# A change to a kernel

A Trainium2 kernel in raw Bass for eight cores. Each change is traced through the code before it is run; then its result is given, and at the end why.

## The inputs

From the reference program:

~~~python
kernel_name = 'mk_rec_standalone_d1_rec_r8_54cc5c'
~~~

The reference program's inputs, by name, type and shape, before any split over the cores:

~~~text
r_emb: float32 [2048, 320]
L0_rec_bn_weight: float32 [320]
L0_rec_bn_bias: float32 [320]
L0_rec_bn_mean: float32 [320]
L0_rec_bn_var: float32 [320]
L0_rec_se_w1: float32 [5, 40]
L0_rec_se_w2: float32 [40, 5]
L0_rec_w_bl: float32 [8, 8]
L0_rec_d_w1: float32 [1024, 12480]
L0_rec_d_b1: float32 [1024]
L0_rec_d_w2: float32 [512, 1024]
L0_rec_d_b2: float32 [512]
L0_rec_d_w3: float32 [1, 512]
L0_rec_d_b3: float32 [1]
~~~

## The kernel

This version passes the check below. Parts that the changes do not touch are left out, as marked.

~~~python
import concourse.bass as bass
from concourse import mybir
CORES = 8
BATCH, FIELDS, EMB = 2048, 40, 8
ROWS = FIELDS * EMB
HID1, HID2, RED = 1024, 512, 5
BN_EPS = 1e-5
P = 128
HALF = P // 2
NB = BATCH // CORES
BTILES = NB // P
BANK = 512
HALVES = HID1 // BANK
GROUP = HALF // EMB
PHASES = 2
ROT = GROUP
KT2 = HID1 // P
PER_BANK = BANK // P
PARTS = 2
LOW_ROW = 32
B2_STEP = 86
BLOCKS = [(0, 1), (2, 3), (4, 4), (1, 3), (3, 2)]
NATURAL = 3
LEFT = [(0, 1), (0, 2), (3, 2), (2, 3)]
SHIFTED = 3
LEFT_RUNS = [(1, 1, 0, 1), (0, 0, 0, 2), (1, 2, 1, 2), (0, 3, 2, 1)]
SPLIT_ROTATION = (0, 1)
CROSS = [(0, 1), (0, 2), (0, 4), (1, 3), (2, 2)]
CROSS_IN_PLACE = [(0, 1), (0, 2), (0, 4), (1, 3), (3, 2)]
def within_tiles():
    mine = [[("step", dl, ((ph, g), (ph, g + 1))) for dl in (1, 2, 3) for g in (0, 2)] + [("four", ph)]
            for ph in range(PHASES)]
    mixed = [("rest",)] + [("step", dl, ((0, 4), (1, 4))) for dl in (1, 2, 3)]
    return [mine[0], mixed + mine[1]]
def feature_tiles():
    tiles = []
    for ph, within in enumerate(within_tiles()):
        for c in range(ROT):
            tiles += [("cross", ph, c, j, blk) for j, blk in (CROSS if c else CROSS_IN_PLACE)]
            share = -(-len(within) // (ROT - c)) if c or ph else 0
            tiles += within[:share]
            within = within[share:]
    return tiles
TILES = feature_tiles()
NT = len(TILES)
BN_COLS, WBL_COLS, MASK_COLS, SE1_COLS = 4 * len(BLOCKS), EMB, P, NATURAL * RED
HEAD = BN_COLS + WBL_COLS + MASK_COLS + SE1_COLS
WARM_UP = 8
FIRST, SECOND, THIRD, STACK = 0, 32, 64, 96
W_RAW = 6
W_RING = 4
P_RING = 4
LEFT_RING = 4
WITHIN_RING = 6
SPLIT = 3
W2_STEP = 76
W2_ROTATION = 6
BN_ORDER = [0, 1, 2, 4, 3]
T_ORDER = [1, 0, 2]
SQUEEZE_AT, EXCITE_AT = 4, 8
def build():
    f32, f32r = mybir.dt.float32, mybir.dt.float32r
    ALU, ACT = mybir.AluOpType, mybir.ActivationFunctionType
    from contextlib import ExitStack
    nc = bass.Bass("TRN2", target_bir_lowering=False)
    def arg(name, shape):
        return nc.dram_tensor(name, shape, f32, kind="ExternalInput").ap()
    x_rows = arg("x_rows", (P, len(BLOCKS), NB))
    head_rows = arg("head_rows", (P, HEAD))
    identity = arg("identity", (P, P))
    se2_cols = arg("se2_cols", (RED, NATURAL * P))
    w1 = arg("w1", (NT, P, HID1))
# ... lines 73 to 77 left out
    out = nc.dram_tensor("out", (BTILES, P, 1), f32, kind="ExternalOutput").ap()
    ctx = ExitStack()
    def sb(name, shape, dt=f32):
        return ctx.enter_context(nc.sbuf_tensor(name, shape, dt))
    def sem(name):
        return ctx.enter_context(nc.semaphore(name))
    wraw = sb("wraw", [P, W_RAW, HID1])
    whi = sb("whi", [P, W_RING, HID1], f32r)
    wlo = sb("wlo", [P, W_RING, HID1], f32r)
    praw = sb("praw", [P, P_RING, NB])
    phi = sb("phi", [P, P_RING, NB], f32r)
    plo = sb("plo", [P, P_RING, NB], f32r)
    v_tab = sb("v_tab", [P, PHASES, len(BLOCKS), NB])
    t_tab = sb("t_tab", [P, PHASES, NATURAL, NB])
    t_twice = sb("t_twice", [P, PHASES, 2, 2, NB])
    left = sb("left", [P, LEFT_RING, SHIFTED, NB])
# ... lines 94 to 104 left out
    head = sb("head", [P, HEAD])
    bn = head[:, 0:BN_COLS].rearrange("p (k n) -> p k n", k=len(BLOCKS))
    wbl = head[:, BN_COLS:BN_COLS + WBL_COLS]
    mask = head[:, BN_COLS + WBL_COLS:HEAD - SE1_COLS]
    se1 = head[:, HEAD - SE1_COLS:HEAD].rearrange("p (k r) -> p k r", k=NATURAL)
    bn_work = sb("bn_work", [P, 6, len(BLOCKS)])
    diag = sb("diag", [P, P])
    idle = sb("idle", [P, BANK], mybir.dt.bfloat16)
    ident = sb("ident", [P, P])
# ... lines 114 to 119 left out
    ones = sb("ones", [P, P], f32r)
    b2_parts = sb("b2_parts", [P, HID2 // PARTS], f32r)
    b2_round = sb("b2_round", [P, HID2 // PARTS], f32r)
    warm = sb("warm", [1, 2])
    bank = ctx.enter_context(nc.psum_tensor("bank", [P, 8, BANK], f32))
    def h1_bank(bt, half):
        return bank[:, HALVES * bt + half, :]
    SMALL = HALVES * BTILES
    SQUEEZE = SMALL + NATURAL
    def turned_bank(half):
        return bank[:, SMALL + half, :]
    def h2_bank(bt, part):
        return h1_bank(0, 0) if bt and part else bank[:, SMALL + HALVES + bt, :]
    y_bank = h1_bank(0, 1)
    def last_columns(bt, part):
        return bt == BTILES - 1 and part == PARTS - 1
    def h2_row(bt):
        return wraw[:, bt, 0:HID2]
    head_in, se_in, ident_in, tail_in, w2_in = (sem(n) for n in ("head_in", "se_in", "ident_in", "tail_in", "w2_in"))
    x_in = [sem(f"x_in{part}") for part in range(2)]
    warm_set, idle_set = sem("warm_set"), sem("idle_set")
    bn_step, bn_root, centred, scaled, diag_ready = (sem(n) for n in ("bn_step", "bn_root", "centred", "scaled", "diag_ready"))
    v_ready = [sem(f"v_ready{blk}") for blk in range(len(BLOCKS))]
    t_psum, t_ready = sem("t_psum"), sem("t_ready")
# ... lines 144 to 147 left out
    left_in = [sem(f"left_in{s}") for s in range(LEFT_RING)]
    within_in = [sem(f"within_in{s}") for s in range(WITHIN_RING)]
    w_in = [sem(f"w_in{s}") for s in range(W_RAW)]
    w_first = sem("w_first")
    products, p_hi, p_lo = sem("products"), sem("p_hi"), sem("p_lo")
    w_hi, w_lo = sem("w_hi"), sem("w_lo")
    tile_done = sem("tile_done")
# ... lines 155 to 158 left out
    b2_cleared, b2_hi, b2_lo = sem("b2_cleared"), sem("b2_hi"), sem("b2_lo")
# ... lines 160 to 166 left out
    rotations = sorted(crosses)
    shifted = [r for r in rotations if r[1]]
    def left_dmas(ph, c):
        return 8 if (ph, c) == SPLIT_ROTATION else 4
    def within_dmas(tile):
        return 4 if tile[0] == "rest" else 8
    def left_slot(ph, c):
        return shifted.index((ph, c)) % LEFT_RING
    def left_count(ph, c):
        at = shifted.index((ph, c))
        return 16 * sum(left_dmas(*r) for r in shifted[at % LEFT_RING:at + 1:LEFT_RING])
    def within_slot(n):
        return withins.index(n) % WITHIN_RING
    def within_count(n):
        at = withins.index(n)
        return 16 * sum(within_dmas(TILES[m]) for m in withins[at % WITHIN_RING:at + 1:WITHIN_RING])
    def rows_of(n):
        return HALF if TILES[n][0] == "rest" else P
    def operands(n):
        tile, rows = TILES[n], rows_of(n)
        if tile[0] == "cross":
            _, ph, c, j, blk = tile
            if n == 0:
                t = bank[:, SMALL, 0:NB]
            elif c == 0:
                t = t_tab[:, ph, 0 if j == 0 else 1, :]
            else:
                t = left[:, left_slot(ph, c), j, :]
            return t, v_tab[:, ph, blk, :]
        return within[0:rows, within_slot(n), 0, :], within[0:rows, within_slot(n), 1, :]
    def group_rows(tab, ph, g, r0, rows):
        p0 = g % 2 * HALF + r0
        return tab[p0:p0 + rows, ph, g // 2, :]
    with ctx, nc.Block() as block:
        @block.sync
        def _(sp):
            def load_right():
                for blk in range(NATURAL, len(BLOCKS)):
                    for h, g in enumerate(BLOCKS[blk]):
                        sp.dma_start(v_tab[h * HALF:(h + 1) * HALF, 1, blk, :],
                                     group_rows(v_tab, 1, g, 0, HALF)).then_inc(right_in, 16)
            def load_twice(ph):
                for copy in range(2):
                    for odd in range(2):
                        sp.dma_start(t_twice[copy * HALF:(copy + 1) * HALF, ph, :, odd, :],
                                     t_tab[odd * HALF:(odd + 1) * HALF, ph, 0:2, :]).then_inc(twice_in[ph], 16)
            def load_left(ph, c):
                slot, signal = left_slot(ph, c), left_in[left_slot(ph, c)]
                at = shifted.index((ph, c))
                if at >= LEFT_RING:
                    sp.wait_ge(products, crosses[shifted[at - LEFT_RING]][-1] + 1)
                for h, g, j, n in sorted(LEFT_RUNS, key=lambda run: run[1] < 2):
                    if (ph, c) == SPLIT_ROTATION:
                        sp.wait_ge(t_ready, T_ORDER.index(g // 2) + 1)
                        runs = [(0, group_rows(t_tab, ph, g, c * EMB, HALF - c * EMB)),
                                (HALF - c * EMB, group_rows(t_tab, ph, g, 0, c * EMB))]
                    else:
                        runs = [(0, t_twice[c * EMB:c * EMB + HALF, ph, g // 2, g % 2, :])]
                    for r0, src in runs:
                        rows = src.shape[0]
                        dst = left[h * HALF + r0:h * HALF + r0 + rows, slot, j:j + n, :]
                        sp.dma_start(dst, src.unsqueeze(1).to_broadcast([rows, n, NB])).then_inc(signal, 16)
            def load_within(n):
                slot, at, tile = within_slot(n), withins.index(n), TILES[n]
                signal = within_in[slot]
                if at >= WITHIN_RING:
                    sp.wait_ge(products, withins[at - WITHIN_RING] + 1)
                def move(side, p0, rows, ph, g, r0):
                    sp.dma_start(within[p0:p0 + rows, slot, side, :],
                                 group_rows((t_tab, v_tab)[side], ph, g, r0, rows)).then_inc(signal, 16)
                if tile[0] == "step":
                    straight = HALF - EMB * tile[1]
# ... lines 239 to 245 left out
                    for q, (ph, g) in enumerate(quarters):
                        move(0, q * HALF // 2, HALF // 2, ph, g, 0)
                        move(1, q * HALF // 2, HALF // 2, ph, g, HALF // 2)
            sp.dma_start(head[:], head_rows).then_inc(head_in, 16)
            sp.dma_start(wraw[:, 0, :], w1[0]).then_inc(w_first, 16)
            sp.dma_start(v_tab[:, 0, 2:, :], x_rows[:, 2:, :]).then_inc(x_in[1], 16)
            sp.dma_start(se2[:], se2_cols).then_inc(se_in, 16)
            load_left(0, 1)
            load_twice(0)
            sp.wait_ge(t_ready, NATURAL)
            sp.wait_ge(v_ready[0], 1)
            sp.wait_ge(v_ready[1], 1)
            sp.wait_ge(v_ready[2], 1)
            load_within(withins[0])
            sp.wait_ge(twice_in[0], 64)
            load_left(0, 2)
            for n, tile in enumerate(TILES):
# ... lines 263 to 265 left out
                elif crosses[tile[1], tile[2]][0] == n:
                    _, ph, c, _, _ = tile
                    if (ph, c) == (1, 1):
                        sp.wait_ge(twice_in[1], 64)
                    if c and (ph, c) > (0, 2):
                        load_left(ph, c)
                    at = rotations.index((ph, c))
                    if (ph, c) == (0, ROT - 2):
                        sp.wait_ge(gated, 2 * NATURAL)
                        load_right()
                        load_twice(1)
                    if (ph, c) == (1, 0):
                        sp.dma_start(ident[:], identity).then_inc(ident_in, 16)
                        sp.dma_start(b1s[:], b1.to_broadcast([P, HID1])).then_inc(tail_in, 16)
                        sp.dma_start(b2s[:], b2.to_broadcast([P, HID2])).then_inc(tail_in, 16)
                        sp.dma_start(w3s[:], w3.to_broadcast([P, HID2])).then_inc(tail_in, 16)
                        sp.dma_start(b3s[:], b3.to_broadcast([P, 1])).then_inc(tail_in, 16)
                    if W2_ROTATION <= at < W2_ROTATION + KT2:
                        k = at - W2_ROTATION
                        sp.dma_start(w2raw[:, k, :], w2[:, k, :]).then_inc(w2_in, 16)
            sp.wait_ge(y_ready, 1)
            sp.dma_start(out.rearrange("b p o -> b (p o)"), y_row[:]).then_inc(out_done, 16)
            sp.wait_ge(out_done, 16)
        @block.gpsimd
        def _(pool):
            nc.gpsimd.memset(ones[:].bitcast(f32), 1.0).then_inc(b2_cleared, 1)
            nc.gpsimd.memset(b2_parts[:].bitcast(f32), 0.0).then_inc(b2_cleared, 1)
            for n in range(1, NT):
                ahead = min(W_RAW, 3 + n // 4)
                if 1 <= n <= 2:
                    pool.wait_ge(x_in[n - 1], 16)
                if n >= ahead:
                    pool.wait_ge(w_lo, n - ahead + 1)
                pool.dma_start(wraw[:, n % W_RAW, :], w1[n]).then_inc(w_in[n % W_RAW], 16)
        @block.scalar
        def _(act):
            def round_w(n):
                if n == 0:
                    act.wait_ge(w_first, 16)
                else:
                    act.wait_ge(w_in[n % W_RAW], 16 * (n // W_RAW + (n % W_RAW > 0)))
                if n >= W_RING:
                    act.wait_ge(tile_done, n - W_RING + 1)
                nc.scalar.activation(whi[:, n % W_RING, :], wraw[:, n % W_RAW, :], ACT.Copy).then_inc(w_hi, 1)
            def round_feature(n):
                act.wait_ge(products, n + 1)
                if n >= P_RING:
                    act.wait_ge(tile_done, n - P_RING + 1)
                rows = rows_of(n)
                nc.scalar.activation(phi[0:rows, n % P_RING, :], praw[0:rows, n % P_RING, :], ACT.Copy).then_inc(p_hi, 1)
            def copy_t(blk):
                act.wait_ge(t_psum, blk + 1)
                nc.scalar.activation(t_tab[:, 0, blk, :], bank[:, SMALL + blk, 0:NB], ACT.Copy).then_inc(t_ready, 1)
            def normalize(blk):
                act.wait_ge(centred, BN_ORDER.index(blk) + 1)
                act.wait_ge(scaled, 1)
                x = v_tab[:, 0, blk, :]
                nc.scalar.activation(x, x, ACT.Identity, scale=bn_work[:, 5, blk:blk + 1],
                                     bias=bn[:, blk, 1:2]).then_inc(v_ready[blk], 1)
            act.dma_start(v_tab[:, 0, 0:2, :], x_rows[:, 0:2, :]).then_inc(x_in[0], 16)
            act.wait_ge(warm_set, 1)
            nc.scalar.activation(warm[:, 1:2], warm[:, 0:1], ACT.Sqrt)
            act.wait_ge(bn_step, 1)
            nc.scalar.activation(bn_work[:, 1, :], bn_work[:, 0, :], ACT.Sqrt).then_inc(bn_root, 1)
            round_w(0)
            copy_t(1)
            normalize(2)
            act.wait_ge(products, 1)
            copy_t(0)
            round_w(1)
            normalize(4)
            round_feature(1)
            copy_t(2)
            normalize(3)
            for n in range(2, NT):
                round_w(n)
                round_feature(n)
                if n == SQUEEZE_AT + 1:
                    act.wait_ge(parts_cleared, 2)
                    act.wait_ge(se_in, 16)
                    for at in (FIRST, SECOND):
                        nc.scalar.activation(se2_parts[at:at + RED, :], se2[:], ACT.Copy).then_inc(squeeze_hi, 1)
                    act.wait_ge(squeeze_done, 1)
                    for at in (FIRST, THIRD):
                        nc.scalar.activation(squeezed_parts[at:at + RED, :], squeezed[:], ACT.Copy).then_inc(squeeze_hi, 1)
                if n == W2_STEP - 1:
                    nc.scalar.activation(warm[:, 1:2], warm[:, 0:1], ACT.Sigmoid)
                if 0 <= n - W2_STEP < KT2:
                    k = n - W2_STEP
                    if k == 0:
                        act.wait_ge(w2_in, 16 * KT2)
                    nc.scalar.activation(w2hi[:, k, :], w2raw[:, k, :], ACT.Copy).then_inc(w2_hi, 1)
                if n == B2_STEP:
                    act.wait_ge(tail_in, 64)
                    act.wait_ge(b2_cleared, 2)
                    for row, dst in ((0, b2_parts), (LOW_ROW, b2_round)):
                        nc.scalar.activation(dst[row:row + 1, :], b2s[row:row + 1, HID2 - HID2 // PARTS:], ACT.Copy).then_inc(b2_hi, 1)
            for bt in range(BTILES):
                for half in range(HALVES):
                    act.wait_ge(h1_turned, HALVES * bt + half + 1)
                    nc.scalar.activation(h1hi[:, bt, half, :], turned_bank(half), ACT.Relu).then_inc(h1_hi, 1)
            act.wait_ge(tail_in, 64)
            act.wait_ge(y_turned, 1)
            nc.scalar.activation(y_row[:], y_bank[0:BTILES, 0:P], ACT.Sigmoid, bias=b3s[0:BTILES, :]).then_inc(y_ready, 1)
        @block.vector
        def _(dve):
            def product(n):
                tile, rows = TILES[n], rows_of(n)
                if tile[0] == "cross":
                    _, ph, c, j, blk = tile
                    if n == 0:
                        dve.wait_ge(t_psum, 1)
                    elif c == 0:
                        if ph == 0:
                            dve.wait_ge(t_ready, 2)
                    else:
                        dve.wait_ge(left_in[left_slot(ph, c)], left_count(ph, c))
                    if ph == 0:
                        dve.wait_ge(v_ready[blk], 1)
                    elif blk >= NATURAL:
                        dve.wait_ge(right_in, 64)
                else:
                    dve.wait_ge(within_in[within_slot(n)], within_count(n))
                if n >= P_RING:
                    dve.wait_ge(p_lo, n - P_RING + 1)
                if tile[0] == "cross" and tile[2] == 0 and tile[3] == 1:
                    if ph == 0:
                        dve.wait_ge(v_ready[len(BLOCKS) - 1], 1)
                    for h in range(2):
                        last = nc.vector.tensor_tensor(praw[h * HALF:(h + 1) * HALF, n % P_RING, :], t_tab[0:HALF, ph, h, :],
                                                       v_tab[0:HALF, ph, NATURAL + h, :], ALU.mult)
                    last.then_inc(products, 1)
                    return
                a, b = operands(n)
                nc.vector.tensor_tensor(praw[0:rows, n % P_RING, :], a, b, ALU.mult).then_inc(products, 1)
            def split_w(n):
                dve.wait_ge(w_hi, n + 1)
                nc.vector.tensor_tensor(wlo[:, n % W_RING, :], wraw[:, n % W_RAW, :], whi[:, n % W_RING, :].bitcast(f32),
                                        ALU.subtract).then_inc(w_lo, 1)
            def split_feature(n):
                rows, slot = rows_of(n), n % P_RING
                dve.wait_ge(p_hi, n + 1)
                dst = phi[HALF:P, slot, :] if rows == HALF else plo[:, slot, :]
                nc.vector.tensor_tensor(dst, praw[0:rows, slot, :], phi[0:rows, slot, :].bitcast(f32),
                                        ALU.subtract).then_inc(p_lo, 1)
            def squeeze():
                dve.wait_ge(squeeze_psum, 1)
                nc.vector.tensor_scalar(squeezed[:], bank[0:RED, SQUEEZE, 0:NB], 1.0 / EMB, 0.0, ALU.mult, ALU.max)\
                    .then_inc(squeeze_done, 1)
            def split_squeeze():
                dve.wait_ge(squeeze_hi, 4)
                nc.vector.tensor_tensor(se2_parts[THIRD:THIRD + RED, :], se2[:], se2_parts[FIRST:FIRST + RED, :].bitcast(f32),
                                        ALU.subtract).then_inc(squeeze_lo, 1)
                nc.vector.tensor_tensor(squeezed_parts[SECOND:SECOND + RED, :], squeezed[:],
                                        squeezed_parts[FIRST:FIRST + RED, :].bitcast(f32), ALU.subtract).then_inc(squeeze_lo, 1)
            def gate(blk):
                dve.wait_ge(gate_psum, blk + 1)
                for tab in (v_tab, t_tab):
                    nc.vector.scalar_tensor_tensor(tab[:, 1, blk, :], bank[:, SMALL + blk, 0:NB], 0.0, tab[:, 0, blk, :],
                                                   ALU.max, ALU.mult).then_inc(gated, 1)
            var_eps, root, inv, sq, corr, scale = (bn_work[:, i, :] for i in range(6))
            nc.vector.memset(idle[:], 0.0).then_inc(idle_set, 1)
            nc.vector.memset(warm[:], 1.0).then_inc(warm_set, 1)
            nc.vector.memset(squeezed_parts[:].bitcast(f32), 0.0).then_inc(parts_cleared, 1)
            nc.vector.memset(se2_parts[:].bitcast(f32), 0.0).then_inc(parts_cleared, 1)
            def centre(blk):
                x = v_tab[:, 0, blk, :]
                nc.vector.tensor_scalar(x, x, bn[:, blk, 2:3], bn[:, blk, 0:1], ALU.subtract, ALU.mult).then_inc(centred, 1)
            def normalize(blk):
                x = v_tab[:, 0, blk, :]
                nc.vector.tensor_scalar(x, x, scale[:, blk:blk + 1], bn[:, blk, 1:2], ALU.mult, ALU.add).then_inc(v_ready[blk], 1)
            dve.wait_ge(head_in, 16)
            nc.vector.tensor_scalar(var_eps, bn[:, :, 3], BN_EPS, None, ALU.add).then_inc(bn_step, 1)
            nc.vector.tensor_tensor(diag[:].rearrange("p (i d) -> p i d", d=EMB),
                                    mask.rearrange("p (i d) -> p i d", d=EMB),
                                    wbl.unsqueeze(1).to_broadcast([P, P // EMB, EMB]), ALU.mult).then_inc(diag_ready, 1)
            dve.wait_ge(bn_root, 1)
            nc.vector.reciprocal(inv, root).then_inc(bn_step, 1)
            dve.wait_ge(bn_step, 2)
            nc.vector.tensor_tensor(sq, inv, var_eps, ALU.mult).then_inc(bn_step, 1)
            dve.wait_ge(bn_step, 3)
            nc.vector.scalar_tensor_tensor(corr, sq, -0.5, inv, ALU.mult, ALU.mult).then_inc(bn_step, 1)
            dve.wait_ge(bn_step, 4)
            nc.vector.scalar_tensor_tensor(scale, corr, 1.5, inv, ALU.add, ALU.mult).then_inc(scaled, 1)
            dve.wait_ge(x_in[0], 16)
            for blk in range(2):
                centre(blk)
                dve.wait_ge(scaled, 1)
                dve.wait_ge(centred, blk + 1)
                normalize(blk)
            dve.wait_ge(v_ready[TILES[0][4]], 1)
            dve.wait_ge(t_psum, 1)
            nc.vector.tensor_tensor(phi[:, 0, :], *operands(0), ALU.mult).then_inc(p_hi, 1)
            product(0)
            dve.wait_ge(products, 1)
            split_feature(0)
            dve.wait_ge(x_in[1], 16)
            centre(2)
            split_w(0)
            centre(4)
            product(1)
            centre(3)
            for n in range(1, NT):
                split_w(n)
                split_feature(n)
                if n < NT - 1:
                    product(n + 1)
                if n == SQUEEZE_AT:
                    squeeze()
# ... lines 475 to 478 left out
                if 0 <= n - W2_STEP < KT2:
                    k = n - W2_STEP
                    dve.wait_ge(w2_hi, k + 1)
                    nc.vector.tensor_tensor(w2lo[:, k, :], w2raw[:, k, :], w2hi[:, k, :].bitcast(f32),
                                            ALU.subtract).then_inc(w2_lo, 1)
                if n == B2_STEP + 1:
                    dve.wait_ge(b2_hi, 2)
                    row = slice(LOW_ROW, LOW_ROW + 1)
                    nc.vector.tensor_tensor(b2_parts[row, :], b2s[row, HID2 - HID2 // PARTS:], b2_round[row, :].bitcast(f32),
                                            ALU.subtract).then_inc(b2_lo, 1)
            dve.wait_ge(tail_in, 64)
            for bt in range(BTILES):
                for half in range(HALVES):
                    cols = slice(half * BANK, (half + 1) * BANK)
                    dve.wait_ge(h1_psum, HALVES * bt + half + 1)
                    nc.vector.tensor_tensor(h1[:, bt, cols], h1_bank(bt, half), b1s[:, cols], ALU.add).then_inc(h1_ready, 1)
                for half in range(HALVES):
                    dve.wait_ge(h1_hi, HALVES * bt + half + 1)
                    nc.vector.scalar_tensor_tensor(h1lo[:, bt, half, :], turned_bank(half), 0.0,
                                                   h1hi[:, bt, half, :].bitcast(f32), ALU.max, ALU.subtract).then_inc(h1_lo, 1)
            for bt in range(BTILES):
                for part in range(PARTS):
# ... lines 501 to 505 left out
                    if not last_columns(bt, part):
                        nc.vector.tensor_tensor(row, total, b2s[:, cols], ALU.add).then_inc(h2_biased, 1)
                        dve.wait_ge(h2_biased, at + 1)
                        total = row
                    nc.vector.scalar_tensor_tensor(row, total, 0.0, w3s[:, cols], ALU.max, ALU.mult,
                                                   accum_out=y[:, bt, part:part + 1]).then_inc(y_sum, 1)
        @block.tensor
        def _(pe):
            def squeeze(blk):
                pe.wait_ge(v_ready[blk], 1)
                rows = HALF if blk == NATURAL - 1 else P
                return nc.tensor.matmul(bank[0:RED, SQUEEZE, 0:NB], se1[0:rows, blk, :], v_tab[0:rows, 0, blk, :],
                                        start=blk == 0, stop=blk == NATURAL - 1)
            def excite():
                pe.wait_ge(squeeze_lo, 2)
                pe.wait_ge(t_ready, NATURAL)
                for blk in range(NATURAL):
                    nc.tensor.matmul(bank[:, SMALL + blk, 0:NB], se2_parts[:, blk * P:(blk + 1) * P], squeezed_parts[:],
                                     start=True, stop=True).then_inc(gate_psum, 1)
            def layer1_first():
                cols = [slice(bt * P, (bt + 1) * P) for bt in range(BTILES)]
                def products(p_part, w_part, start):
                    for bt in range(BTILES):
                        for h in range(HALVES):
                            last = nc.tensor.matmul(h1_bank(bt, h), p_part[:, 0, cols[bt]], w_part[:, 0, h * BANK:(h + 1) * BANK],
                                                    start=start, stop=False)
                    return last
                products(phi, whi, True)
                pe.wait_ge(p_lo, 1)
                products(plo, whi, False)
                pe.wait_ge(w_lo, 1)
                return products(phi, wlo, False)
            def layer1(n, bt):
                slot, ws = n % P_RING, n % W_RING
                cols = slice(bt * P, (bt + 1) * P)
                whole, lo = phi[:, slot, cols], plo[:, slot, cols]
                final = n == NT - 1
                w = [[part[:, ws, h * BANK:(h + 1) * BANK] for h in range(HALVES)] for part in (whi, wlo)]
                if rows_of(n) == HALF:
                    for h in range(HALVES):
                        nc.tensor.matmul(h1_bank(bt, h), whole, w[0][h], start=False, stop=False)
                    for h in range(HALVES):
                        last = nc.tensor.matmul(h1_bank(bt, h), whole, w[1][h], start=False, stop=False)
                    return last
                if final:
                    for h in range(HALVES):
                        nc.tensor.matmul(h1_bank(bt, h), whole, w[0][h], start=False, stop=False)
                        nc.tensor.matmul(h1_bank(bt, h), whole, w[1][h], start=False, stop=False)
                        last = nc.tensor.matmul(h1_bank(bt, h), lo, w[0][h], start=False, stop=True)
                        last.then_inc(h1_psum, 1)
                    return None
                for h in range(HALVES):
                    nc.tensor.matmul(h1_bank(bt, h), whole, w[0][h], start=False, stop=False)
                pe.wait_ge(w_lo, n + 1)
                for h in range(HALVES):
                    nc.tensor.matmul(h1_bank(bt, h), whole, w[1][h], start=False, stop=False)
                pe.wait_ge(p_lo, n + 1)
                for h in range(HALVES):
                    last = nc.tensor.matmul(h1_bank(bt, h), lo, w[0][h], start=False, stop=False)
                return last
            def tile_ready(n):
                pe.wait_ge(w_hi, n + 1)
                pe.wait_ge(p_hi, n + 1)
                if rows_of(n) == HALF or n == NT - 1:
                    pe.wait_ge(w_lo, n + 1)
                    pe.wait_ge(p_lo, n + 1)
            def turn(bt):
                pe.wait_ge(ident_in, 16)
                for half in range(HALVES):
                    pe.wait_ge(h1_ready, HALVES * bt + half + 1)
                    if bt:
                        pe.wait_ge(h1_lo, HALVES * (bt - 1) + half + 1)
                    for q in range(PER_BANK):
                        k = half * PER_BANK + q
                        last = nc.tensor.transpose(turned_bank(half)[:, q * P:(q + 1) * P], h1[:, bt, k * P:(k + 1) * P], ident[:])
                    last.then_inc(h1_turned, 1)
            def layer2(bt, half, part, cols):
                pe.wait_ge(h1_lo, HALVES * bt + half + 1)
                for q in range(PER_BANK):
                    k = half * PER_BANK + q
                    hi, lo = (part[:, bt, half, q * P:(q + 1) * P] for part in (h1hi, h1lo))
                    dst = h2_bank(bt, part)[:, cols]
                    nc.tensor.matmul(dst, hi, w2hi[:, k, cols], start=k == 0 and not last_columns(bt, part), stop=False)
                    nc.tensor.matmul(dst, hi, w2lo[:, k, cols], start=False, stop=False)
                    last = nc.tensor.matmul(dst, lo, w2hi[:, k, cols], start=False, stop=k == KT2 - 1)
                return last
            def turn_sum(part):
                pe.wait_ge(y_sum, PARTS * (BTILES - 1) + part + 1)
                return nc.tensor.matmul(y_bank[0:BTILES, 0:P], y[:, :, part], ident[:], start=part == 0, stop=part == PARTS - 1)
            def project(blk):
                pe.wait_ge(v_ready[blk], 1)
                nc.tensor.matmul(bank[:, SMALL + blk, 0:NB], diag[:], v_tab[:, 0, blk, :], start=True, stop=True).then_inc(t_psum, 1)
            pe.wait_ge(idle_set, 1)
            for _ in range(WARM_UP):
                nc.tensor.matmul(bank[:, SQUEEZE, :], idle[:, 0:P], idle[:], start=True, stop=True)
            pe.wait_ge(diag_ready, 1)
            project(0)
            project(1)
            for n in range(NT - SPLIT):
                tile_ready(n)
# ... lines 606 to 616 left out
            for n in range(NT - SPLIT, NT):
                tile_ready(n)
                layer1(n, 0)
            pe.wait_ge(w2_lo, KT2)
            pe.wait_ge(gated, 2 * NATURAL)
            for n in range(NT - SPLIT, NT):
                if n == NT - 1:
# ... lines 624 to 629 left out
            for part in range(PARTS):
                cols = slice(part * HID2 // PARTS, (part + 1) * HID2 // PARTS)
                if last_columns(1, part):
                    pe.wait_ge(b2_lo, 1)
                    nc.tensor.matmul(h2_bank(1, part)[:, cols], ones[:], b2_parts[:], start=True, stop=False)
                for half in range(HALVES):
                    last = layer2(1, half, part, cols)
                last.then_inc(h2_psum, 1)
            for part in range(PARTS):
                last = turn_sum(part)
# ... lines 640 to 645 left out
    def columns(phase, i, j):
        first = ((0 if phase else len(pair)) + pair[i, j]) * EMB
        return list(range(first, first + EMB))
    order = []
    for tile in TILES:
        rows = []
# ... lines 652 to 656 left out
        elif tile[0] == "step":
# ... lines 658 to 671 left out
def kernel(**inputs):
    import numpy as np
    from concourse.bass_utils import run_bass_kernel_spmd
    def get(name):
        return np.asarray(inputs["L0_rec_" + name])
    def by_block(a):
        groups = a.reshape(-1, HALF, a.shape[1])
        return groups[np.array(BLOCKS)].reshape(len(BLOCKS), P, -1).transpose(1, 0, 2)
    bn = np.stack([get("bn_weight"), get("bn_bias"), get("bn_mean"), get("bn_var")], axis=1)
    field_of = np.arange(P) // EMB
    shared = {
        "head_rows": np.concatenate([by_block(bn).reshape(P, BN_COLS),
                                     np.tile(get("w_bl").T, (P // EMB, 1)),
# ... lines 685 to 701 left out
~~~

## The check

Each version is built for the chip and then run in the instruction-level simulator with its race detector on. The run must end, and the outputs must be finite and agree with the reference within bounds. A version can fail by a data race, a semaphore race, a deadlock, NaN or inf, wrong values, a read of memory that it has not written, or a refusal by the build. The simulator fills memory that was never written with NaN and refuses most reads of bytes that still belong to an earlier tile.

## Change 1, to the kernel above

~~~diff
--- before.py
+++ after.py
@@ -10,6 +10,7 @@
 NB = BATCH // CORES
 BTILES = NB // P
 BANK = 512
+HALF_BANK = BANK // 2
 HALVES = HID1 // BANK
 GROUP = HALF // EMB
 PHASES = 2
@@ -45,7 +46,7 @@
 NT = len(TILES)
 BN_COLS, WBL_COLS, MASK_COLS, SE1_COLS = 4 * len(BLOCKS), EMB, P, NATURAL * RED
 HEAD = BN_COLS + WBL_COLS + MASK_COLS + SE1_COLS
-WARM_UP = 8
+WARM_UP = 6
 FIRST, SECOND, THIRD, STACK = 0, 32, 64, 96
 W_RAW = 6
 W_RING = 4
@@ -56,6 +57,7 @@
 W2_STEP = 76
 W2_ROTATION = 6
 BN_ORDER = [0, 1, 2, 4, 3]
+BY_QUEUE = 2
 T_ORDER = [1, 0, 2]
 SQUEEZE_AT, EXCITE_AT = 4, 8
 def build():
@@ -107,7 +109,7 @@
     wbl = head[:, BN_COLS:BN_COLS + WBL_COLS]
     mask = head[:, BN_COLS + WBL_COLS:HEAD - SE1_COLS]
     se1 = head[:, HEAD - SE1_COLS:HEAD].rearrange("p (k r) -> p k r", k=NATURAL)
-    bn_work = sb("bn_work", [P, 6, len(BLOCKS)])
+    bn_work = sb("bn_work", [P, 7, len(BLOCKS)])
     diag = sb("diag", [P, P])
     idle = sb("idle", [P, BANK], mybir.dt.bfloat16)
     ident = sb("ident", [P, P])
@@ -136,7 +138,8 @@
     def h2_row(bt):
         return wraw[:, bt, 0:HID2]
     head_in, se_in, ident_in, tail_in, w2_in = (sem(n) for n in ("head_in", "se_in", "ident_in", "tail_in", "w2_in"))
-    x_in = [sem(f"x_in{part}") for part in range(2)]
+    x_in = [sem(f"x_in{part}") for part in range(4)]
+    bn_in, left_split = sem("bn_in"), sem("left_split")
     warm_set, idle_set = sem("warm_set"), sem("idle_set")
     bn_step, bn_root, centred, scaled, diag_ready = (sem(n) for n in ("bn_step", "bn_root", "centred", "scaled", "diag_ready"))
     v_ready = [sem(f"v_ready{blk}") for blk in range(len(BLOCKS))]
@@ -148,7 +151,8 @@
     left_in = [sem(f"left_in{s}") for s in range(LEFT_RING)]
     within_in = [sem(f"within_in{s}") for s in range(WITHIN_RING)]
     w_in = [sem(f"w_in{s}") for s in range(W_RAW)]
-    w_first = sem("w_first")
+    w_first = [sem(f"w_first{part}") for part in range(HALVES + 1)]
+    w_half, w_half_lo = sem("w_half"), sem("w_half_lo")
     products, p_hi, p_lo = sem("products"), sem("p_hi"), sem("p_lo")
     w_hi, w_lo = sem("w_hi"), sem("w_lo")
     tile_done = sem("tile_done")
@@ -167,7 +171,7 @@
     rotations = sorted(crosses)
     shifted = [r for r in rotations if r[1]]
     def left_dmas(ph, c):
-        return 8 if (ph, c) == SPLIT_ROTATION else 4
+        return 4
     def within_dmas(tile):
         return 4 if tile[0] == "rest" else 8
     def left_slot(ph, c):
@@ -197,6 +201,8 @@
     def group_rows(tab, ph, g, r0, rows):
         p0 = g % 2 * HALF + r0
         return tab[p0:p0 + rows, ph, g // 2, :]
+    def split_runs(ph, c, g):
+        return [(0, group_rows(t_tab, ph, g, c * EMB, HALF - c * EMB)), (HALF - c * EMB, group_rows(t_tab, ph, g, 0, c * EMB))]
     with ctx, nc.Block() as block:
         @block.sync
         def _(sp):
@@ -217,9 +223,10 @@
                     sp.wait_ge(products, crosses[shifted[at - LEFT_RING]][-1] + 1)
                 for h, g, j, n in sorted(LEFT_RUNS, key=lambda run: run[1] < 2):
                     if (ph, c) == SPLIT_ROTATION:
-                        sp.wait_ge(t_ready, T_ORDER.index(g // 2) + 1)
-                        runs = [(0, group_rows(t_tab, ph, g, c * EMB, HALF - c * EMB)),
-                                (HALF - c * EMB, group_rows(t_tab, ph, g, 0, c * EMB))]
+                        if g // 2 != T_ORDER[0]:
+                            continue
+                        sp.wait_ge(t_ready, 1)
+                        runs = split_runs(ph, c, g)
                     else:
                         runs = [(0, t_twice[c * EMB:c * EMB + HALF, ph, g // 2, g % 2, :])]
                     for r0, src in runs:
@@ -246,9 +253,12 @@
                     for q, (ph, g) in enumerate(quarters):
                         move(0, q * HALF // 2, HALF // 2, ph, g, 0)
                         move(1, q * HALF // 2, HALF // 2, ph, g, HALF // 2)
-            sp.dma_start(head[:], head_rows).then_inc(head_in, 16)
-            sp.dma_start(wraw[:, 0, :], w1[0]).then_inc(w_first, 16)
-            sp.dma_start(v_tab[:, 0, 2:, :], x_rows[:, 2:, :]).then_inc(x_in[1], 16)
+            sp.dma_start(head[:, 0:BN_COLS], head_rows[:, 0:BN_COLS]).then_inc(bn_in, 16)
+            sp.dma_start(v_tab[:, 0, 0, :], x_rows[:, 0, :]).then_inc(x_in[0], 16)
+            sp.dma_start(head[:, BN_COLS:], head_rows[:, BN_COLS:]).then_inc(head_in, 16)
+            for blk in range(1, NATURAL):
+                sp.dma_start(v_tab[:, 0, blk, :], x_rows[:, blk, :]).then_inc(x_in[blk], 16)
+            sp.dma_start(v_tab[:, 0, NATURAL:, :], x_rows[:, NATURAL:, :]).then_inc(x_in[NATURAL], 16)
             sp.dma_start(se2[:], se2_cols).then_inc(se_in, 16)
             load_left(0, 1)
             load_twice(0)
@@ -288,22 +298,36 @@
             sp.wait_ge(out_done, 16)
         @block.gpsimd
         def _(pool):
-            nc.gpsimd.memset(ones[:].bitcast(f32), 1.0).then_inc(b2_cleared, 1)
-            nc.gpsimd.memset(b2_parts[:].bitcast(f32), 0.0).then_inc(b2_cleared, 1)
-            for n in range(1, NT):
-                ahead = min(W_RAW, 3 + n // 4)
-                if 1 <= n <= 2:
-                    pool.wait_ge(x_in[n - 1], 16)
+            def load_split_left():
+                ph, c = SPLIT_ROTATION
+                pool.wait_ge(t_ready, 2)
+                for h, g, j, n in LEFT_RUNS:
+                    if g // 2 == T_ORDER[1]:
+                        for r0, src in split_runs(ph, c, g):
+                            rows = src.shape[0]
+                            dst = left[h * HALF + r0:h * HALF + r0 + rows, left_slot(ph, c), j:j + n, :]
+                            pool.dma_start(dst, src.unsqueeze(1).to_broadcast([rows, n, NB])).then_inc(left_split, 16)
+            for n in range(BY_QUEUE, NT):
+                ahead = min(W_RAW, 4 + n // 12)
+                if n == BY_QUEUE:
+                    pool.wait_ge(x_in[1], 16)
+                if n == BY_QUEUE + 1:
+                    pool.wait_ge(x_in[NATURAL], 16)
+                if n == ahead:
+                    load_split_left()
                 if n >= ahead:
-                    pool.wait_ge(w_lo, n - ahead + 1)
+                    pool.wait_ge(w_lo, n - ahead) if n > ahead else pool.wait_ge(w_half_lo, HALVES)
                 pool.dma_start(wraw[:, n % W_RAW, :], w1[n]).then_inc(w_in[n % W_RAW], 16)
+                if n == 2 * W_RAW:
+                    nc.gpsimd.memset(ones[:].bitcast(f32), 1.0).then_inc(b2_cleared, 1)
+                    nc.gpsimd.memset(b2_parts[:].bitcast(f32), 0.0).then_inc(b2_cleared, 1)
         @block.scalar
         def _(act):
             def round_w(n):
-                if n == 0:
-                    act.wait_ge(w_first, 16)
+                if n == 1:
+                    act.wait_ge(w_first[HALVES], 16)
                 else:
-                    act.wait_ge(w_in[n % W_RAW], 16 * (n // W_RAW + (n % W_RAW > 0)))
+                    act.wait_ge(w_in[n % W_RAW], 16 * (n // W_RAW + (n % W_RAW >= BY_QUEUE)))
                 if n >= W_RING:
                     act.wait_ge(tile_done, n - W_RING + 1)
                 nc.scalar.activation(whi[:, n % W_RING, :], wraw[:, n % W_RAW, :], ACT.Copy).then_inc(w_hi, 1)
@@ -316,27 +340,33 @@
             def copy_t(blk):
                 act.wait_ge(t_psum, blk + 1)
                 nc.scalar.activation(t_tab[:, 0, blk, :], bank[:, SMALL + blk, 0:NB], ACT.Copy).then_inc(t_ready, 1)
-            def normalize(blk):
-                act.wait_ge(centred, BN_ORDER.index(blk) + 1)
-                act.wait_ge(scaled, 1)
+            def centre(blk):
                 x = v_tab[:, 0, blk, :]
-                nc.scalar.activation(x, x, ACT.Identity, scale=bn_work[:, 5, blk:blk + 1],
-                                     bias=bn[:, blk, 1:2]).then_inc(v_ready[blk], 1)
-            act.dma_start(v_tab[:, 0, 0:2, :], x_rows[:, 0:2, :]).then_inc(x_in[0], 16)
+                nc.scalar.activation(x, x, ACT.Identity, scale=-1.0, bias=bn[:, blk, 2:3]).then_inc(centred, 1)
+            for h in range(HALVES):
+                cols = slice(h * BANK, (h + 1) * BANK)
+                act.dma_start(wraw[:, 0, cols], w1[0][:, cols]).then_inc(w_first[h], 16)
+            act.dma_start(wraw[:, 1, :], w1[1]).then_inc(w_first[HALVES], 16)
             act.wait_ge(warm_set, 1)
             nc.scalar.activation(warm[:, 1:2], warm[:, 0:1], ACT.Sqrt)
             act.wait_ge(bn_step, 1)
             nc.scalar.activation(bn_work[:, 1, :], bn_work[:, 0, :], ACT.Sqrt).then_inc(bn_root, 1)
-            round_w(0)
+            for blk in range(NATURAL):
+                act.wait_ge(x_in[blk], 16)
+                centre(blk)
+            for h in range(HALVES):
+                cols = slice(h * BANK, (h + 1) * BANK)
+                act.wait_ge(w_first[h], 16)
+                nc.scalar.activation(whi[:, 0, cols], wraw[:, 0, cols], ACT.Copy).then_inc(w_half, 1)
             copy_t(1)
-            normalize(2)
             act.wait_ge(products, 1)
             copy_t(0)
             round_w(1)
-            normalize(4)
+            act.wait_ge(x_in[NATURAL], 16)
+            centre(4)
             round_feature(1)
             copy_t(2)
-            normalize(3)
+            centre(3)
             for n in range(2, NT):
                 round_w(n)
                 round_feature(n)
@@ -380,6 +410,8 @@
                             dve.wait_ge(t_ready, 2)
                     else:
                         dve.wait_ge(left_in[left_slot(ph, c)], left_count(ph, c))
+                        if (ph, c) == SPLIT_ROTATION:
+                            dve.wait_ge(left_split, 64)
                     if ph == 0:
                         dve.wait_ge(v_ready[blk], 1)
                     elif blk >= NATURAL:
@@ -398,8 +430,14 @@
                     return
                 a, b = operands(n)
                 nc.vector.tensor_tensor(praw[0:rows, n % P_RING, :], a, b, ALU.mult).then_inc(products, 1)
+            def split_first():
+                for h in range(HALVES):
+                    cols = slice(h * BANK, (h + 1) * BANK)
+                    dve.wait_ge(w_half, h + 1)
+                    last = nc.vector.tensor_tensor(wlo[:, 0, cols], wraw[:, 0, cols], whi[:, 0, cols].bitcast(f32), ALU.subtract)
+                    last.then_inc(w_half_lo, 1)
             def split_w(n):
-                dve.wait_ge(w_hi, n + 1)
+                dve.wait_ge(w_hi, n)
                 nc.vector.tensor_tensor(wlo[:, n % W_RING, :], wraw[:, n % W_RAW, :], whi[:, n % W_RING, :].bitcast(f32),
                                         ALU.subtract).then_inc(w_lo, 1)
             def split_feature(n):
@@ -423,35 +461,32 @@
                 for tab in (v_tab, t_tab):
                     nc.vector.scalar_tensor_tensor(tab[:, 1, blk, :], bank[:, SMALL + blk, 0:NB], 0.0, tab[:, 0, blk, :],
                                                    ALU.max, ALU.mult).then_inc(gated, 1)
-            var_eps, root, inv, sq, corr, scale = (bn_work[:, i, :] for i in range(6))
+            var_eps, root, inv, sq, corr, scale, inv_weight = (bn_work[:, i, :] for i in range(7))
             nc.vector.memset(idle[:], 0.0).then_inc(idle_set, 1)
             nc.vector.memset(warm[:], 1.0).then_inc(warm_set, 1)
             nc.vector.memset(squeezed_parts[:].bitcast(f32), 0.0).then_inc(parts_cleared, 1)
             nc.vector.memset(se2_parts[:].bitcast(f32), 0.0).then_inc(parts_cleared, 1)
-            def centre(blk):
-                x = v_tab[:, 0, blk, :]
-                nc.vector.tensor_scalar(x, x, bn[:, blk, 2:3], bn[:, blk, 0:1], ALU.subtract, ALU.mult).then_inc(centred, 1)
             def normalize(blk):
                 x = v_tab[:, 0, blk, :]
+                dve.wait_ge(centred, BN_ORDER.index(blk) + 1)
                 nc.vector.tensor_scalar(x, x, scale[:, blk:blk + 1], bn[:, blk, 1:2], ALU.mult, ALU.add).then_inc(v_ready[blk], 1)
-            dve.wait_ge(head_in, 16)
+            dve.wait_ge(bn_in, 16)
             nc.vector.tensor_scalar(var_eps, bn[:, :, 3], BN_EPS, None, ALU.add).then_inc(bn_step, 1)
-            nc.vector.tensor_tensor(diag[:].rearrange("p (i d) -> p i d", d=EMB),
-                                    mask.rearrange("p (i d) -> p i d", d=EMB),
-                                    wbl.unsqueeze(1).to_broadcast([P, P // EMB, EMB]), ALU.mult).then_inc(diag_ready, 1)
             dve.wait_ge(bn_root, 1)
             nc.vector.reciprocal(inv, root).then_inc(bn_step, 1)
             dve.wait_ge(bn_step, 2)
             nc.vector.tensor_tensor(sq, inv, var_eps, ALU.mult).then_inc(bn_step, 1)
+            nc.vector.scalar_tensor_tensor(inv_weight, inv, -1.0, bn[:, :, 0], ALU.mult, ALU.mult).then_inc(bn_step, 1)
             dve.wait_ge(bn_step, 3)
             nc.vector.scalar_tensor_tensor(corr, sq, -0.5, inv, ALU.mult, ALU.mult).then_inc(bn_step, 1)
-            dve.wait_ge(bn_step, 4)
-            nc.vector.scalar_tensor_tensor(scale, corr, 1.5, inv, ALU.add, ALU.mult).then_inc(scaled, 1)
-            dve.wait_ge(x_in[0], 16)
-            for blk in range(2):
-                centre(blk)
-                dve.wait_ge(scaled, 1)
-                dve.wait_ge(centred, blk + 1)
+            dve.wait_ge(bn_step, 5)
+            nc.vector.scalar_tensor_tensor(scale, corr, 1.5, inv_weight, ALU.add, ALU.mult).then_inc(scaled, 1)
+            dve.wait_ge(head_in, 16)
+            nc.vector.tensor_tensor(diag[:].rearrange("p (i d) -> p i d", d=EMB),
+                                    mask.rearrange("p (i d) -> p i d", d=EMB),
+                                    wbl.unsqueeze(1).to_broadcast([P, P // EMB, EMB]), ALU.mult).then_inc(diag_ready, 1)
+            dve.wait_ge(scaled, 1)
+            for blk in range(NATURAL):
                 normalize(blk)
             dve.wait_ge(v_ready[TILES[0][4]], 1)
             dve.wait_ge(t_psum, 1)
@@ -459,15 +494,13 @@
             product(0)
             dve.wait_ge(products, 1)
             split_feature(0)
-            dve.wait_ge(x_in[1], 16)
-            centre(2)
-            split_w(0)
-            centre(4)
+            split_first()
             product(1)
-            centre(3)
             for n in range(1, NT):
                 split_w(n)
                 split_feature(n)
+                if n <= 2:
+                    normalize(BN_ORDER[NATURAL + n - 1])
                 if n < NT - 1:
                     product(n + 1)
                 if n == SQUEEZE_AT:
@@ -524,17 +557,18 @@
                                      start=True, stop=True).then_inc(gate_psum, 1)
             def layer1_first():
                 cols = [slice(bt * P, (bt + 1) * P) for bt in range(BTILES)]
-                def products(p_part, w_part, start):
-                    for bt in range(BTILES):
-                        for h in range(HALVES):
+                def products(p_part, w_part, start, ready=None):
+                    for h in range(HALVES):
+                        if ready:
+                            pe.wait_ge(ready, h + 1)
+                        for bt in range(BTILES):
                             last = nc.tensor.matmul(h1_bank(bt, h), p_part[:, 0, cols[bt]], w_part[:, 0, h * BANK:(h + 1) * BANK],
                                                     start=start, stop=False)
                     return last
-                products(phi, whi, True)
+                products(phi, whi, True, w_half)
                 pe.wait_ge(p_lo, 1)
                 products(plo, whi, False)
-                pe.wait_ge(w_lo, 1)
-                return products(phi, wlo, False)
+                return products(phi, wlo, False, w_half_lo)
             def layer1(n, bt):
                 slot, ws = n % P_RING, n % W_RING
                 cols = slice(bt * P, (bt + 1) * P)
@@ -556,7 +590,7 @@
                     return None
                 for h in range(HALVES):
                     nc.tensor.matmul(h1_bank(bt, h), whole, w[0][h], start=False, stop=False)
-                pe.wait_ge(w_lo, n + 1)
+                pe.wait_ge(w_lo, n)
                 for h in range(HALVES):
                     nc.tensor.matmul(h1_bank(bt, h), whole, w[1][h], start=False, stop=False)
                 pe.wait_ge(p_lo, n + 1)
@@ -564,10 +598,11 @@
                     last = nc.tensor.matmul(h1_bank(bt, h), lo, w[0][h], start=False, stop=False)
                 return last
             def tile_ready(n):
-                pe.wait_ge(w_hi, n + 1)
                 pe.wait_ge(p_hi, n + 1)
+                if n:
+                    pe.wait_ge(w_hi, n)
                 if rows_of(n) == HALF or n == NT - 1:
-                    pe.wait_ge(w_lo, n + 1)
+                    pe.wait_ge(w_lo, n)
                     pe.wait_ge(p_lo, n + 1)
             def turn(bt):
                 pe.wait_ge(ident_in, 16)
@@ -596,9 +631,19 @@
                 pe.wait_ge(v_ready[blk], 1)
                 nc.tensor.matmul(bank[:, SMALL + blk, 0:NB], diag[:], v_tab[:, 0, blk, :], start=True, stop=True).then_inc(t_psum, 1)
             pe.wait_ge(idle_set, 1)
-            for _ in range(WARM_UP):
-                nc.tensor.matmul(bank[:, SQUEEZE, :], idle[:, 0:P], idle[:], start=True, stop=True)
+            def keep_busy(times, cols=BANK):
+                for _ in range(times):
+                    nc.tensor.matmul(bank[:, SQUEEZE, 0:cols], idle[:, 0:P], idle[:, 0:cols], start=True, stop=True)
+            keep_busy(WARM_UP)
+            pe.wait_ge(bn_root, 1)
+            keep_busy(1)
+            for step in (2, 3, 5):
+                pe.wait_ge(bn_step, step)
+                keep_busy(1, HALF_BANK)
+            pe.wait_ge(scaled, 1)
+            keep_busy(1, HALF_BANK)
             pe.wait_ge(diag_ready, 1)
+            keep_busy(1, HALF_BANK)
             project(0)
             project(1)
             for n in range(NT - SPLIT):
~~~

### Trace

1. The diff, hunk by hunk.
- Constants: `HALF_BANK` = 256, `WARM_UP` 8→6, `BY_QUEUE = 2`. `bn_work` grows from 6 to 7 rows (20 bytes more per partition).
- Semaphores: `x_in` becomes four; `bn_in`, `left_split`, `w_half`, `w_half_lo` are new; `w_first` becomes three.
- `left_dmas` always gives 4; `split_runs` is a helper.
- sync: `load_left` for `SPLIT_ROTATION` keeps only block `T_ORDER[0]`; the head and x loads are split up.
- gpsimd: `load_split_left`, loads from n = 2, new `ahead`, memsets moved to n = 12.
- scalar: loads w1[0] in halves and w1[1]; does `centre` instead of `normalize`; tile 0 is rounded in halves.
- vector: `split_first`, `w_hi`/`w_lo` counts lowered by one, `inv_weight`, every `normalize`.
- tensor: half-wise `layer1_first`, lowered counts, `keep_busy`.

2. Batch norm arithmetic. ACT gives `scale=-1.0, bias=bn[:, blk, 2:3]`, so mean − x. `inv_weight` is −inv·weight, and `scale` is (corr + 1.5)·inv_weight. The product is (x − mean)·weight·inv·(corr + 1.5), and the bias is added by `normalize`. The signs cancel, so the values agree with the former form.

3. `bn_step` counts. var_eps makes 1, reciprocal 2, sq 3, inv_weight 4, corr 5. All five increments come from the vector queue, which the Trainium skill calls strict FIFO. `corr` waits for 3 and reads sq and inv; `scale` waits for 5, which covers inv_weight at 4. PE's waits at 2, 3 and 5 are reachable. `normalize` sits behind `dve.wait_ge(scaled, 1)`. The chain holds.

4. Does ACT read `bn` before it lands? `centre(0)` follows `act.wait_ge(bn_step, 1)`, whose increment follows `dve.wait_ge(bn_in, 16)`. Each x block is guarded by `x_in[blk]`, blocks 3 and 4 by `x_in[NATURAL]` before `centre(4)`. `centred` counts in order 0, 1, 2, 4, 3, which is `BN_ORDER`. At n = 1 the vector engine normalizes `BN_ORDER[3]` = 4, before product(2), which needs block 4; at n = 2 it normalizes block 3, before product(3). The order matches the need.

5. Mask, wbl and se1 now arrive under `head_in`. `diag` is made after `dve.wait_ge(head_in, 16)`, and PE waits on `diag_ready` before any project, so a later squeeze on PE is also behind it. `keep_busy` writes bank 7, `idle[:, 0:256]` is inside 512 columns, and the first squeeze comes later on the same PE queue.

6. Weight ring. round_w(n) for n ≥ 1 leaves `w_hi` = n; split_w(n) waits for n and leaves `w_lo` = n. For `w_in`: n = 2 expects 16, n = 6 expects 16·(1+0) = 16, n = 7 16, n = 8 32. Slots 0 and 1 have their first load under `w_first`, so the counts agree. On pool, n = 4 waits `w_half_lo` ≥ 2; n = 6 overwrites slot 0 after that wait; n = 7 waits `w_lo` ≥ 3, past split_w(1). At n = 12 `ahead` is 5, the wait is 7, and slot 0's tile 6 is split. At n = 24 `ahead` is 6 and the wait is 18, exactly the slot's tile. No early overwrite is found.

7. Tile 0 in halves. `split_first` waits `w_half` h + 1 and `layer1_first` waits `w_half` and `w_half_lo` per half; with `start=True` each of the four banks is cleared once, by its own first matmul. The hidden PE lines between 606 and 616, where `tile_done` presumably rises, are not printed.

8. Left operand of rotation (0, 1). Sync keeps g = 2 and 3: two runs of two DMAs, 64, and `left_count` is 16·4 = 64. Pool takes g = 0 and 1: four DMAs, `left_split` 64. Pool waits `t_ready` ≥ 2; ACT copies t blocks in order 1, 0, 2, so block 0 is present. The product waits on both semaphores. This operand itself is covered.

9. The removed wait on sync. Formerly `sp.wait_ge(t_ready, T_ORDER.index(g // 2) + 1)` ran for all four runs, and sorting puts g = 2, 3 first and g = 1, 0 last. The last waits were therefore for `T_ORDER.index(0) + 1` = 2. Now `if g // 2 != T_ORDER[0]: continue` skips g = 1 and 0, and the remaining wait is `sp.wait_ge(t_ready, 1)`. Did anything else on sync lean on the 2? The next call after `load_left(0, 1)` is `load_twice(0)`.

10. Its body is printed whole: four `sp.dma_start(t_twice[...], t_tab[odd * HALF:(odd + 1) * HALF, ph, 0:2, :])` and no wait. Index `0:2` covers t blocks 0 and 1. Block 1 is written by copy_t(1), `t_ready` = 1; block 0 by copy_t(0), `t_ready` = 2. The wait `sp.wait_ge(t_ready, NATURAL)` stands only after `load_twice(0)`.

11. Could another earlier wait on sync order copy_t(0)? Before `load_left(0, 1)` sync only issues loads. `at` is 0, so the `products` wait is not taken. On ACT, copy_t(0) comes after copy_t(1) and after `act.wait_ge(products, 1)`; nothing in it waits on `twice_in`. So ACT's write of `t_tab[:, 0, 0, :]` and the sync DMAs' read of the same bytes have no order either way. Pool's own wait for 2 does not hold sync back.

12. Consequence. When copy_t(1) finishes, sync may issue four left DMAs and then the four `load_twice` DMAs while ACT is yet to run or is running copy_t(0). The read can meet unwritten bytes of block 0 and copy them to `t_twice`, which feeds rotations from c = 2. Whether the bytes are stale depends on timing; the missing order does not.

13. Deadlock in brief: ACT's copy_t(0) needs product(0), which needs project(0) and normalized block 1; `split_first` needs only ACT's halves, issued before copy_t(1). Pool's stop at n = 4 needs `t_ready` 2, which does not depend on w1[4]. No cycle is seen in the printed lines.

14. Weighing: the one fault is the unordered pair in steps 9 to 11, present on every schedule. A read of memory that it has not written is a possible failure on some timings, but the race detector should meet the pair first. The forecast is a data race on `t_tab` block 0 between sync's `load_twice(0)` and ACT's `copy_t(0)`.

Verdict before the run: it fails with a data race (chance of passing: 4 in 100).

### Result

The version failed with a data race.

~~~text
RaceCondition: Single-core race (core 0)
READ(t_tab) without proper synchronization with prior op WRITE(t_tab) which is Activation instruction #12, but this READ is only synchronized with Activation instructions through #11. The current op is SDMA packets on HWDGE queue of SP (qSPDynamicHW) engines 0,1,2,3,4,5,6,7,8,9,10,11,12,13,14,15 (#11 on engine 0).
Prior Instruction I-532 : ACT Activation out=[dt.float32@t_tab_set:[[1536, 128], [1, 256]]] in=[dt.float32@bank_set+2048:[[4096, 128], [1, 256]], 0, 1, 0] func=ActivationFunctionType.Copy  update:S[t_ready]++1
Current Instruction I-59 :  SP DMACopy out=[dt.float32@t_twice_set:[[2048, 64], [512, 2], [1, 256]]] in=[dt.float32@t_tab_set:[[1536, 64], [256, 2], [1, 256]]] queue=qSPDynamicHW mode=Copy oob_is_err=True cce_op=AluOpType.bypass single_packet=False ant_dge_precooked=False  update:S[twice_in0]+=16
~~~

## Trying a fix

Steps 9 to 11 found it. `bank_set+2048` is bank `SMALL` times 512, so I-532 is `copy_t(0)`; I-59 is a `load_twice(0)` DMA. Its order stops at Activation #11, `copy_t(1)`. Sync needs `t_ready` at 2 before `load_twice(0)`, while the early left loads stay.

~~~diff
--- before.py
+++ after.py
@@ -262,4 +262,5 @@
             sp.dma_start(se2[:], se2_cols).then_inc(se_in, 16)
             load_left(0, 1)
+            sp.wait_ge(t_ready, 2)
             load_twice(0)
             sp.wait_ge(t_ready, NATURAL)
~~~

The count 2 is reached only after both `copy_t(1)` and `copy_t(0)`, the writers of the two blocks that `load_twice(0)` reads. No cycle arises: `copy_t(0)` needs `products` at 1, which rests on loads issued earlier on sync. No count or space changes. The weight ring, `centred` order and `left_split` total of 64 recount correctly; a fault in the left-out lines, hidden by this first stop, is the remaining risk. Chance of passing: 90 in 100.

The patched version passed the check.

The run confirms that a wait for 2 before `load_twice(0)` closes the reported race and that no other fault shows in the simulator; the patched version was not run on a chip. The patch cures the fault and gives up nothing, since each of the four DMAs reads both blocks. Moving `sp.wait_ge(t_ready, NATURAL)` above `load_twice(0)` would also order the pair, but would hold the copies for block 2 as well.

## Why change 1 failed

A DMA that reads what another engine wrote must be ordered after that write has completed, by a semaphore wait on the issuing queue or by a chain of such waits; the Trainium skill's page "Trainium Architecture — The Big Picture" says that engines synchronize only through semaphores. Before the change, the waits of the last runs in `load_left(0, 1)` held the queue back. A chip could be harmed too: the DMA may copy a block not yet written. That run was not made.

The trace in hindsight. The trace's forecast was right. Steps 9 to 11 decided it: the lost wait for 2, the unguarded `0:2` read, and the missing order. Step 7 touches left-out PE lines and says so. The report bears out the missing order that steps 11 and 12 state; a read of unwritten bytes, which steps 12 and 14 leave to timing, was not reported in any run. The pass of the patched version supports steps 6, 8 and 13 in the simulator.

To carry over. When a semaphore wait is removed from a queue, lowered or moved to another queue, check every later instruction on the old queue that relied on the count waited for there, here `load_twice(0)` relying on `t_ready` 2.
